# A change to a kernel

A Trainium2 kernel in Tile for eight cores. Each change is traced through the code before it is run; then its result is given, and at the end why.

## The inputs

From the reference program:

~~~python
kernel_name = 'mk_hybrid_d1_jaxref_r8_16f0fa'
~~~

The reference program's inputs, by name, type and shape, before any split over the cores:

~~~text
L0_attn_a_x: bfloat16 [8, 512, 128]
L0_attn_a_in_proj_w: bfloat16 [512, 128]
L0_attn_a_sel_proj_w: bfloat16 [2072, 128]
L0_attn_a_out_proj_w: bfloat16 [128, 512]
L0_attn_a_A_log: bfloat16 [8]
L0_attn_a_dt_bias: bfloat16 [8]
L0_attn_a_rms_weight: bfloat16 [512]
L0_attn_b_in_proj_w: bfloat16 [384, 128]
L0_attn_b_in_proj_b: bfloat16 [384]
L0_attn_b_out_proj_w: bfloat16 [128, 128]
L0_attn_b_out_proj_b: bfloat16 [128]
L0_ffn_weight: bfloat16 [128, 128]
L0_ffn_alpha: bfloat16 [1]
L0_ffn_bias: bfloat16 [128]
~~~

## The kernel

This version passes the check below.

~~~python
import math
import concourse.tile as tile
from concourse import mybir
F32 = mybir.dt.float32
BF16 = mybir.dt.bfloat16
AF = mybir.ActivationFunctionType
OP = mybir.AluOpType
AX = mybir.AxisListType
MM = OP.mult
NPE = 2
LAG = 3
def input_shard_spec() -> dict[str, tuple]:
    return {"L0_attn_a_x": (("core_a", "core_b", "hbm"), None, None)}
def kernel(tc: tile.TileContext, ins: dict, outs: list) -> None:
    nc = tc.nc
    V, S, G, T, Y = nc.vector, nc.scalar, nc.gpsimd, nc.tensor, nc.sync
    out = outs[0]
    x = ins["L0_attn_a_x"]
    win = ins["L0_attn_a_in_proj_w"]
    wsel = ins["L0_attn_a_sel_proj_w"]
    wout = ins["L0_attn_a_out_proj_w"]
    with (
        tc.sbuf_pool(name="sb", bufs=1) as sb,
        tc.sbuf_pool(name="wk", bufs=3) as wk,
        tc.psum_pool(name="pA", bufs=2) as pA,
        tc.psum_pool(name="pB", bufs=2) as pB,
        tc.psum_pool(name="pC", bufs=2) as pC,
        tc.psum_pool(name="pD", bufs=2) as pD,
    ):
        def ps(pool, shape, dtype=F32, name="p"):
            return pool.tile(shape, dtype, name=name, tag="p")
        S.preload_act_table_set("natural_log_exp_and_others")
        xa = sb.tile([128, 4, 128], BF16, name="xa")
        Y.dma_start(out=xa[:], in_=x[0].rearrange("(c p) d -> p c d", p=128))
        ws_n = sb.tile([24, 128], BF16, name="ws_n")
        Y.dma_start(out=ws_n[:], in_=wsel[2048:2072, :])
        dtb = sb.tile([128, 8], BF16, name="dtb")
        G.dma_start(out=dtb[:], in_=ins["L0_attn_a_dt_bias"][:].partition_broadcast(128))
        alog = sb.tile([128, 8], BF16, name="alog")
        G.dma_start(out=alog[:], in_=ins["L0_attn_a_A_log"][:].partition_broadcast(128))
        wu_n = sb.tile([128, 4, 128], BF16, name="wu_n")
        Y.dma_start(out=wu_n[:], in_=win.rearrange("(p b) d -> p b d", b=4))
        wc = sb.tile([128, 4, 2, 128], BF16, name="wc")
        wb = sb.tile([128, 4, 3, 128], BF16, name="wb")
        for hh in range(2):
            pr = slice(hh * 64, hh * 64 + 64)
            Y.dma_start(out=wc[pr], in_=wsel[1024:2048, :].rearrange("(g k i j) d -> k i g j d", k=2, i=64, j=2)[hh])
            Y.dma_start(out=wb[pr, :, 0:2], in_=wsel[0:1024, :].rearrange("(g k i j) d -> k i g j d", k=2, i=64, j=2)[hh])
        wo_n = sb.tile([128, 4, 128], BF16, name="wo_n")
        Y.dma_start(out=wo_n[:], in_=wout.rearrange("o (b p) -> o b p", p=128))
        xr = sb.tile([128, 4, 128], BF16, name="xr")
        Y.dma_start(out=xr[:], in_=x[0].rearrange("(p c) d -> p c d", c=4))
        vecs = sb.tile([8, 128], BF16, name="vecs")
        Y.dma_start(out=vecs[0:4], in_=ins["L0_attn_a_rms_weight"].rearrange("(a b) -> a b", b=128))
        Y.dma_start(out=vecs[4:7], in_=ins["L0_attn_b_in_proj_b"].rearrange("(a b) -> a b", b=128))
        Y.dma_start(out=vecs[7:8], in_=ins["L0_attn_b_out_proj_b"].rearrange("(a b) -> a b", b=128))
        wf_n = sb.tile([128, 128], BF16, name="wf_n")
        Y.dma_start(out=wf_n[:], in_=ins["L0_ffn_weight"][:, :])
        alpha = sb.tile([128, 1], BF16, name="alpha")
        Y.dma_start(out=alpha[:], in_=ins["L0_ffn_alpha"][:].partition_broadcast(128))
        fbias = sb.tile([128, 128], BF16, name="fbias")
        Y.dma_start(out=fbias[:], in_=ins["L0_ffn_bias"][:].partition_broadcast(128))
        bo_b = sb.tile([128, 128], BF16, name="bo_b")
        Y.dma_start(out=bo_b[:], in_=ins["L0_attn_b_out_proj_b"][:].partition_broadcast(128))
        wqkv_n = sb.tile([128, 3, 128], BF16, name="wqkv_n")
        Y.dma_start(out=wqkv_n[:], in_=ins["L0_attn_b_in_proj_w"].rearrange("(p b) d -> p b d", b=3))
        wbo_n = sb.tile([128, 128], BF16, name="wbo_n")
        Y.dma_start(out=wbo_n[:], in_=ins["L0_attn_b_out_proj_w"][:, :])
        onesb = sb.tile([128, 128], BF16, name="onesb")
        V.memset(onesb[:], 1.0)
        eps5 = sb.tile([128, 1], F32, name="eps5")
        V.memset(eps5[:], 1e-5)
        eps6 = sb.tile([128, 1], F32, name="eps6")
        V.memset(eps6[:], 1e-6)
        toff = sb.tile([128, 2, 32], F32, name="toff")
        V.memset(toff[:, 0], 0.0)
        V.memset(toff[:, 1], 0.25)
        TTa = sb.tile([128, 4, 128], BF16, name="TTa")
        V.memset(TTa[:], 0.0)
        TTb = sb.tile([128, 4, 128], BF16, name="TTb")
        V.memset(TTb[:], 0.0)
        idb = sb.tile([128, 128], BF16, name="idb")
        G.affine_select(out=idb[:], in_=onesb[:], pattern=[[-1, 128]], compare_op=OP.is_equal,
                        fill=0.0, base=0, channel_multiplier=1)
        tri = sb.tile([128, 128], BF16, name="tri")
        G.affine_select(out=tri[:], in_=onesb[:], pattern=[[1, 128]], compare_op=OP.is_ge,
                        fill=0.0, base=0, channel_multiplier=-1)
        sh1 = sb.tile([128, 128], BF16, name="sh1")
        G.affine_select(out=sh1[:], in_=onesb[:], pattern=[[-1, 128]], compare_op=OP.is_equal,
                        fill=0.0, base=-1, channel_multiplier=1)
        sh2 = sb.tile([128, 128], BF16, name="sh2")
        G.affine_select(out=sh2[:], in_=onesb[:], pattern=[[-1, 128]], compare_op=OP.is_equal,
                        fill=0.0, base=127, channel_multiplier=128)
        zm = sb.tile([128, 128], BF16, name="zm")
        bigp = sb.tile([128, 128], BF16, name="bigp")
        V.memset(bigp[:], 30000.0)
        G.affine_select(out=zm[:], in_=bigp[:], pattern=[[1, 128]], compare_op=OP.is_gt,
                        fill=0.0, base=0, channel_multiplier=-1)
        G.affine_select(out=zm[:], in_=zm[:], pattern=[[1, 128]], compare_op=OP.is_ge,
                        fill=-30000.0, base=0, channel_multiplier=-1)
        blk0 = sb.tile([128, 16], BF16, name="blk0")
        G.affine_select(out=blk0[:], in_=onesb[:, 0:16], pattern=[[-8, 16]], compare_op=OP.is_ge,
                        fill=0.0, base=0, channel_multiplier=1)
        blk = sb.tile([128, 16], BF16, name="blk")
        G.affine_select(out=blk[:], in_=blk0[:], pattern=[[8, 16]], compare_op=OP.is_ge,
                        fill=0.0, base=7, channel_multiplier=-1)
        oht = sb.tile([128, 8], BF16, name="oht")
        V.tensor_tensor(out=oht[:], in0=idb[:, 0:8], in1=idb[:, 8:16], op=OP.add)
        def layernorm(src, dst):
            st = wk.tile([128, 4, 6], F32, name="bnst")
            mv = wk.tile([128, 4, 2], F32, name="bnmv")
            for c in range(4):
                V.bn_stats(out=st[:, c], in_=src[:, c])
                V.bn_aggr(out=mv[:, c], in_=st[:, c])
            lnv = wk.tile([128, 4], F32, name="lnv")
            S.activation(lnv[:], mv[:, :, 1], AF.Ln, bias=eps5[:])
            rs = wk.tile([128, 4], F32, name="rs")
            S.activation(rs[:], lnv[:], AF.Exp, scale=-0.5)
            for c in range(4):
                V.tensor_scalar(out=dst[:, c], in0=src[:, c], scalar1=mv[:, c, 0:1],
                                scalar2=rs[:, c:c + 1], op0=OP.subtract, op1=MM)
        def transpose4(src, pool):
            p = ps(pool, [128, 4, 128], BF16)
            for c in range(4):
                T.transpose(p[:, c], src[:, c], idb[:])
            return p
        def sm(name, shape=(128, 4, 8), dt=F32):
            return sb.tile(list(shape), dt, name=name)
        bc8 = lambda t: t[:].unsqueeze(1).to_broadcast([128, 4, 8])
        z1 = sb.tile([128, 4, 128], BF16, name="z1")
        layernorm(xa, z1)
        aneg = sm("aneg", (128, 8))
        S.activation(aneg[:], alog[:], AF.Exp)
        wsT = sb.tile([128, 24], BF16, name="wsT")
        p = ps(pD, [128, 24], BF16)
        T.transpose(p[:], ws_n[:], idb[0:24, 0:24])
        S.copy(wsT[:], p[:])
        zT = sb.tile([128, 4, 128], BF16, name="zT")
        p = transpose4(z1, pD)
        V.tensor_copy(zT[:], p[:])
        psc = ps(pA, [128, 4, 24])
        for c in range(4):
            T.matmul(psc[:, c], zT[:, c], wsT[:], start=True, stop=True)
        ex = sm("ex", (128, 2, 4, 8))
        a0 = sm("a0")
        V.tensor_tensor(out=a0[:], in0=psc[:, :, 0:8], in1=bc8(dtb), op=OP.add)
        V.scalar_tensor_tensor(out=ex[:, 0], in0=a0[:], scalar=-1.0, in1=a0[:], op0=MM, op1=OP.min)
        V.tensor_scalar(out=ex[:, 1], in0=psc[:, :, 8:16], scalar1=-1.0, scalar2=80.0, op0=MM, op1=OP.min)
        ee = sm("ee", (128, 2, 4, 8))
        S.activation(ee[:], ex[:], AF.Exp)
        l1 = sm("l1")
        S.activation(l1[:], ee[:, 0], AF.Ln, bias=1.0)
        S.preload_act_table_set("trig_and_small")
        vv = sm("vv", (128, 3, 4, 8))
        V.scalar_tensor_tensor(out=vv[:, 0], in0=a0[:], scalar=0.0, in1=l1[:], op0=OP.max, op1=OP.add)
        V.tensor_tensor(out=vv[:, 1], in0=vv[:, 0], in1=psc[:, :, 16:24], op=MM)
        vh = sm("vh", (128, 2, 3, 4, 8), BF16)
        V.tensor_copy(vh[:, 0, 0:2], vv[:, 0:2])
        V.tensor_tensor(out=vh[:, 1, 0:2], in0=vv[:, 0:2], in1=vh[:, 0, 0:2], op=OP.subtract)
        pcum = ps(pC, [128, 2, 4, 8])
        for k in range(2):
            T.matmul(pcum[:], tri[:], vh[:, k, 0:2], start=(k == 0), stop=False, skip_group_check=True)
        for j in range(1, 4):
            for k in range(2):
                T.matmul(pcum[:, 1, j:4], onesb[:], vh[:, k, 1, 0:4 - j], start=False,
                         stop=(j == 3 and k == 1), skip_group_check=True)
        MAGIC = 12582912.0
        ya = sm("ya", (128, 2, 32))
        V.scalar_tensor_tensor(out=ya[:], in0=pcum[:, 1].rearrange("p c h -> p (c h)").unsqueeze(1).to_broadcast([128, 2, 32]),
                               scalar=1.0 / (2.0 * math.pi), in1=toff[:], op0=MM, op1=OP.add)
        kk = sm("kk", (128, 2, 32))
        V.tensor_scalar(out=kk[:], in0=ya[:], scalar1=MAGIC, scalar2=MAGIC, op0=OP.add, op1=OP.subtract)
        V.tensor_tensor(out=ya[:], in0=ya[:], in1=kk[:], op=OP.subtract)
        S.activation(TTa[:, :, 0:16].rearrange("p c (k h) -> p k c h", k=2),
                     ya[:].rearrange("p k (c h) -> p k c h", c=4), AF.Sin, scale=6.283185)
        S.preload_act_table_set("natural_log_exp_and_others")
        p = transpose4(TTa, pD)
        TRa = sb.tile([128, 4, 128], BF16, name="TRa")
        V.tensor_copy(TRa[:], p[:])
        tdr = nc.dram_tensor("trig_rows", [16, 512], BF16)
        Y.dma_start(out=tdr[:, :], in_=TRa[0:16].rearrange("p c t -> p (c t)"))
        trig = sb.tile([128, 8, 2, 512], BF16, name="trig")
        for h in range(NPE, 8):
            Y.dma_start(out=trig[:, h], in_=tdr[:, :].rearrange("(k h) t -> h k t", k=2)[h].partition_broadcast(128))
        lam = sm("lam")
        V.tensor_scalar(out=lam[:], in0=ee[:, 1], scalar1=1.0, scalar2=None, op0=OP.add)
        V.reciprocal(out=lam[:], in_=lam[:])
        gam = sm("gam")
        V.tensor_tensor(out=gam[:], in0=lam[:], in1=vv[:, 0], op=MM)
        V.tensor_tensor(out=vv[:, 2], in0=vv[:, 0], in1=gam[:], op=OP.subtract)
        V.tensor_copy(vh[:, 0, 2], vv[:, 2])
        V.tensor_tensor(out=vh[:, 1, 2], in0=vv[:, 2], in1=vh[:, 0, 2], op=OP.subtract)
        ptot = ps(pC, [128, 2, 4, 8])
        for k in range(2):
            T.matmul(ptot[:, 0], onesb[:], vh[:, k, 0], start=(k == 0), stop=False, skip_group_check=True)
        for k in range(2):
            T.matmul(ptot[:, 1], sh1[:], vh[:, k, 2], start=False, stop=False, skip_group_check=True)
            T.matmul(ptot[:, 1, 0:3], sh2[:], vh[:, k, 2, 1:4], start=False, stop=(k == 1), skip_group_check=True)
        cumA = sm("cumA")
        V.scalar_tensor_tensor(out=cumA[:], in0=pcum[:, 0], scalar=-1.0, in1=bc8(aneg), op0=MM, op1=MM)
        V.tensor_copy(TTb[:, :, 0:8], cumA[:])
        V.tensor_tensor(out=TTb[:, :, 8:16], in0=cumA[:], in1=TTb[:, :, 0:8], op=OP.subtract)
        p = transpose4(TTb, pD)
        TRb = sb.tile([128, 4, 128], BF16, name="TRb")
        V.tensor_copy(TRb[:], p[:])
        ww = sm("ww", (128, 2, 4, 8))
        V.tensor_tensor(out=ww[:, 0], in0=gam[:], in1=ptot[:, 1], op=OP.add)
        V.tensor_copy(ww[:, 1], gam[:])
        V.tensor_scalar(out=ww[:], in0=ww[:], scalar1=1e-18, scalar2=None, op0=OP.max)
        lw = sm("lw", (128, 2, 4, 8))
        S.activation(lw[:], ww[:], AF.Ln)
        rr = sm("rr")
        V.tensor_tensor(out=rr[:], in0=lw[:, 1], in1=lw[:, 0], op=OP.subtract)
        bs = sm("bs")
        V.tensor_tensor(out=bs[:], in0=lw[:, 0], in1=cumA[:], op=OP.subtract)
        dec = sm("dec", (128, 3, 4, 8))
        V.scalar_tensor_tensor(out=dec[:, 2], in0=ptot[:, 0], scalar=-1.0, in1=bc8(aneg), op0=MM, op1=MM)
        V.tensor_tensor(out=dec[:, 0], in0=dec[:, 2], in1=bs[:], op=OP.add)
        V.tensor_copy(dec[:, 1], cumA[:])
        edec = sm("edec", (128, 3, 4, 8))
        S.activation(edec[:], dec[:], AF.Exp)
        wq = sm("wq", (128, 2, 4, 8))
        V.tensor_tensor(out=wq[:], in0=TTa[:, :, 0:16].rearrange("p c (k h) -> p k c h", k=2),
                        in1=edec[:, 0].unsqueeze(1).to_broadcast([128, 2, 4, 8]), op=MM)
        V.tensor_scalar(out=wb[:, :, 2], in0=wb[:, :, 0], scalar1=-1.0, scalar2=None, op0=MM)
        AT = sb.tile([128, 8, 3, 128], BF16, name="AT")
        for h in range(8):
            g, k = h // 2, (h % 2) * 64
            p = ps(pB, [128, 2, 128])
            T.matmul(p[:], wc[k:k + 64, g, 0], wb[k:k + 64, g, 0:2], start=True, stop=False)
            T.matmul(p[:], wc[k:k + 64, g, 1], wb[k:k + 64, g, 1:3], start=False, stop=True)
            S.copy(AT[:, h, 0:2], p[:])
            V.tensor_scalar(out=AT[:, h, 2], in0=p[:, 1], scalar1=-1.0, scalar2=None, op0=MM)
        wuT = sb.tile([128, 128, 4], BF16, name="wuT")
        p = transpose4(wu_n, pD)
        V.tensor_copy(wuT[:].rearrange("d p b -> d b p"), p[:])
        u = sb.tile([128, 4, 512], BF16, name="u")
        for c in range(4):
            p = ps(pA, [128, 512])
            T.matmul(p[:], zT[:, c], wuT[:].rearrange("d p b -> d (p b)"), start=True, stop=True)
            S.copy(u[:, c], p[:])
        uq = sb.tile([128, 2, 3, 512], BF16, name="uq")
        Q = sb.tile([128, 3, 2, 512], BF16, name="Q")
        for c in range(3):
            for k in range(2):
                G.tensor_tensor(out=uq[:, k, c].rearrange("p (h q) -> p h q", h=8),
                                in0=u[:, c].rearrange("p (h q) -> p h q", h=8),
                                in1=wq[:, k, c].unsqueeze(2).to_broadcast([128, 8, 64]), op=MM)
                p = ps(pA, [128, 512])
                T.matmul(p[:], z1[:, c], uq[:, k, c], start=True, stop=True)
                if c == 0:
                    S.copy(Q[:, c, k], p[:])
                else:
                    tmp = wk.tile([128, 512], F32, name="qtmp")
                    G.tensor_tensor(out=tmp[:].rearrange("p (h q) -> p h q", h=8),
                                    in0=Q[:, c - 1, k].rearrange("p (h q) -> p h q", h=8),
                                    in1=edec[:, 2, c].unsqueeze(2).to_broadcast([128, 8, 64]), op=MM)
                    V.tensor_tensor(out=Q[:, c, k], in0=p[:], in1=tmp[:], op=OP.add)
        yd = sb.tile([128, 4, 8, 64], BF16, name="yd")
        yo = sb.tile([128, 3, 8, 64], BF16, name="yo")
        yT = sb.tile([128, 4, 512], BF16, name="yT")
        yq = sb.tile([128, 4, 512], BF16, name="yq")
        PRs = {}
        def decay(h):
            DM = wk.tile([128, 4, 128], BF16, name="DM")
            for c in range(4):
                V.tensor_scalar(out=DM[:, c], in0=zm[:], scalar1=rr[:, c, h:h + 1], scalar2=0.0,
                                op0=OP.add, op1=OP.min)
            pe = ps(pC, [128, 4, 128])
            T.matmul(pe[:], oht[:, h:h + 1].to_broadcast([128, 128]), TRb[:], start=True, stop=False)
            T.matmul(pe[:], idb[:], DM[:], start=False, stop=True)
            E = wk.tile([128, 4, 128], BF16, name="E")
            for c in range(4):
                S.activation(E[:, c], pe[:, c], AF.Exp, bias=bs[:, c, h:h + 1])
            return E
        def rotate(h):
            zz = wk.tile([128, 2, 4, 128], BF16, name="zz")
            for k in range(2):
                if h < NPE:
                    p = ps(pA, [128, 4, 128])
                    T.matmul(p[:], idb[:, k * 8 + h:k * 8 + h + 1].to_broadcast([128, 128]), TRa[:],
                             start=True, stop=True)
                    V.tensor_tensor(out=zz[:, k], in0=zT[:], in1=p[:], op=MM)
                else:
                    V.tensor_tensor(out=zz[:, k], in0=zT[:], in1=trig[:, h, k].rearrange("p (c t) -> p c t", c=4), op=MM)
            PR = sb.tile([128, 2, 4, 128], BF16, name=f"PR{h}")
            p = ps(pB, [128, 4, 128])
            T.matmul(p[:], AT[:, h, 0], zz[:, 0], start=True, stop=False)
            T.matmul(p[:], AT[:, h, 2], zz[:, 1], start=False, stop=True)
            S.copy(PR[:, 0], p[:])
            p = ps(pB, [128, 4, 128])
            T.matmul(p[:], AT[:, h, 0], zz[:, 1], start=True, stop=False)
            T.matmul(p[:], AT[:, h, 1], zz[:, 0], start=False, stop=True)
            S.copy(PR[:, 1], p[:])
            PRs[h] = PR
            return zz, PR
        def inner(h, zz, PR, E):
            pg = ps(pC, [128, 4, 128])
            for c in range(4):
                T.matmul(pg[:, c], zz[:, 0, c], PR[:, 0, c], start=True, stop=False)
                T.matmul(pg[:, c], zz[:, 1, c], PR[:, 1, c], start=False, stop=True)
            M = wk.tile([128, 4, 128], BF16, name="M")
            V.tensor_tensor(out=M[:], in0=pg[:], in1=E[:], op=MM)
            py = ps(pD, [128, 4, 64])
            for c in range(4):
                T.matmul(py[:, c], M[:, c], u[:, c, h * 64:h * 64 + 64], start=True, stop=True)
            S.copy(yd[:, :, h], py[:])
        def off(h):
            PR = PRs[h]
            py = ps(pA, [128, 3, 64])
            hs = slice(h * 64, h * 64 + 64)
            for c in range(3):
                T.matmul(py[:, c], PR[:, 0, c + 1], Q[:, c, 0, hs], start=True, stop=False)
                T.matmul(py[:, c], PR[:, 1, c + 1], Q[:, c, 1, hs], start=False, stop=True)
            V.tensor_tensor(out=yo[:, :, h], in0=py[:],
                            in1=edec[:, 1, 1:4, h:h + 1].to_broadcast([128, 3, 64]), op=MM)
        def ytrans(b):
            p = ps(pD, [128, 4, 128])
            for c in range(4):
                T.matmul(p[:, c], yd[:, c, 2 * b:2 * b + 2].rearrange("p h q -> p (h q)"), idb[:],
                         start=True, stop=(c == 0), skip_group_check=True)
                if c:
                    T.matmul(p[:, c], yo[:, c - 1, 2 * b:2 * b + 2].rearrange("p h q -> p (h q)"), idb[:],
                             start=False, stop=True, skip_group_check=True)
            V.tensor_copy(yT[:, b].rearrange("p (c t) -> p c t", c=4), p[:])
            if b == 3:
                S.activation(yq[:, b].rearrange("p (c t) -> p c t", c=4), p[:], AF.Square)
            else:
                G.tensor_tensor(out=yq[:, b], in0=yT[:, b], in1=yT[:, b], op=MM)
        for h in range(8 + LAG):
            if h < 8:
                E = decay(h)
                zz, PR = rotate(h)
                inner(h, zz, PR, E)
            if h >= LAG:
                off(h - LAG)
                if (h - LAG) % 2 == 1:
                    ytrans((h - LAG) // 2)
        p = ps(pD, [128, 8], BF16)
        T.transpose(p[:], vecs[:], idb[0:8, 0:8])
        vecT = sb.tile([128, 8], F32, name="vecT")
        V.tensor_copy(vecT[:], p[:])
        p = transpose4(wo_n, pD)
        woT = sb.tile([128, 4, 128], BF16, name="woT")
        for b in range(4):
            V.tensor_scalar(out=woT[:, b], in0=p[:, b], scalar1=vecT[:, b:b + 1], scalar2=None, op0=MM)
        aw = sb.tile([128, 128], F32, name="aw")
        asum = sb.tile([128, 1], F32, name="asum")
        S.activation(aw[:], wf_n[:], AF.Abs, accum_out=asum[:])
        onesf = sb.tile([128, 128], F32, name="onesf")
        G.memset(onesf[:], 1.0)
        p = ps(pD, [128, 1])
        T.matmul(p[:], onesf[:], asum[:], start=True, stop=True)
        thr = sb.tile([128, 2], F32, name="thr")
        V.tensor_scalar(out=thr[:, 0:1], in0=p[:], scalar1=1.0 / 16384.0, scalar2=0.7, op0=MM, op1=MM)
        V.tensor_scalar(out=thr[:, 1:2], in0=thr[:, 0:1], scalar1=-1.0, scalar2=None, op0=MM)
        tn = sb.tile([128, 2, 128], BF16, name="tn")
        V.tensor_scalar(out=tn[:, 0], in0=wf_n[:], scalar1=thr[:, 0:1], scalar2=None, op0=OP.is_gt)
        V.tensor_scalar(out=tn[:, 1], in0=wf_n[:], scalar1=thr[:, 1:2], scalar2=None, op0=OP.is_lt)
        tern = sb.tile([128, 128], BF16, name="tern")
        V.tensor_tensor(out=tern[:], in0=tn[:, 0], in1=tn[:, 1], op=OP.subtract)
        V.tensor_scalar(out=tern[:], in0=tern[:], scalar1=alpha[:], scalar2=None, op0=MM)
        p = ps(pD, [128, 128], BF16)
        T.transpose(p[:], tern[:], idb[:])
        wtT = sb.tile([128, 128], BF16, name="wtT")
        V.tensor_copy(wtT[:], p[:])
        p = ps(pD, [128, 3, 128], BF16)
        for b in range(3):
            T.transpose(p[:, b], wqkv_n[:, b], idb[:])
        wqkvT = sb.tile([128, 128, 3], BF16, name="wqkvT")
        V.tensor_copy(wqkvT[:].rearrange("d p b -> d b p"), p[:])
        wqkvF = wqkvT[:].rearrange("d p b -> d (p b)")
        wvT = sb.tile([128, 8, 16], BF16, name="wvT")
        G.tensor_copy(wvT[:], wqkvF[:, 256:384].rearrange("p (h d) -> p d h", d=8))
        wbo_p = sb.tile([128, 8, 16], BF16, name="wbo_p")
        G.tensor_copy(wbo_p[:], wbo_n[:].rearrange("p (h d) -> p d h", d=8))
        p = ps(pD, [128, 2, 128], BF16)
        T.transpose(p[:, 0], wbo_n[:], idb[:])
        T.transpose(p[:, 1], wbo_p[:].rearrange("p d h -> p (d h)"), idb[:])
        wboT = sb.tile([128, 2, 128], BF16, name="wboT")
        V.tensor_copy(wboT[:], p[:])
        bvb = sb.tile([128, 128], BF16, name="bvb")
        V.tensor_copy(bvb[:], vecT[:, 6:7].to_broadcast([128, 128]))
        p = ps(pD, [128, 128])
        T.matmul(p[:], bvb[:], wboT[:, 0], start=True, stop=True)
        bof = sb.tile([128, 128], F32, name="bof")
        V.tensor_tensor(out=bof[:], in0=p[:], in1=bo_b[:], op=OP.add)
        fb4 = lambda: fbias[:].unsqueeze(1).to_broadcast([128, 4, 128])
        pss = ps(pC, [128, 4])
        pa = ps(pB, [128, 4, 128])
        for b in range(4):
            for c in range(4):
                lw_ = yT[:, b].rearrange("p (t c) -> p c t", c=4)[:, c]
                lq_ = yq[:, b].rearrange("p (t c) -> p c t", c=4)[:, c]
                T.matmul(pa[:, c], lw_, woT[:, b], start=(b == 0 and c == 0), stop=(b == 3 and c == 3), skip_group_check=True)
                T.matmul(pss[:, c:c + 1], lq_, onesb[:, 0:1], start=(b == 0 and c == 0), stop=(b == 3 and c == 3), skip_group_check=True)
        l2 = sb.tile([128, 4], F32, name="l2")
        S.activation(l2[:], pss[:], AF.Ln, bias=eps6[:], scale=1.0 / 512.0)
        r2 = sb.tile([128, 4], F32, name="r2")
        S.activation(r2[:], l2[:], AF.Exp, scale=-0.5)
        x1 = sb.tile([128, 4, 128], F32, name="x1")
        for c in range(4):
            V.scalar_tensor_tensor(out=x1[:, c], in0=pa[:, c], scalar=r2[:, c:c + 1], in1=xr[:, c],
                                   op0=MM, op1=OP.add)
        def ffn(src, dst):
            sbias = wk.tile([128, 4, 128], F32, name="sbias")
            G.tensor_tensor(out=sbias[:], in0=src[:], in1=fb4(), op=OP.add)
            z = wk.tile([128, 4, 128], BF16, name="zf")
            layernorm(src, z)
            p = transpose4(z, pD)
            zt = wk.tile([128, 4, 128], BF16, name="ztf")
            V.tensor_copy(zt[:], p[:])
            p = ps(pA, [128, 4, 128])
            for c in range(4):
                T.matmul(p[:, c], zt[:, c], wtT[:], start=True, stop=True)
            V.tensor_tensor(out=dst[:], in0=p[:], in1=sbias[:], op=OP.add)
        x2 = sb.tile([128, 4, 128], BF16, name="x2")
        ffn(x1, x2)
        x2r = sb.tile([128, 512], BF16, name="x2r")
        grp = [list(range(8))]
        with tc.collective(replica_groups=grp, shared_outs=[x2r[:]], sems=1) as cc:
            (recv,) = cc.sems
            inc = cc.remote_dma_broadcast_einops(
                x2r[:], x2[:].rearrange("p c d -> p (c d)"), remote_sem=recv,
                rearrange="R (S i) f -> S (R i) f")
            cc.wait_inc(recv, inc, acquire=[x2r[:]])
        x2v = x2r[:].rearrange("p (c d) -> p c d", c=4)
        z3 = sb.tile([128, 4, 128], BF16, name="z3")
        layernorm(x2v, z3)
        x2b = sb.tile([128, 4, 128], F32, name="x2b")
        G.tensor_tensor(out=x2b[:], in0=x2v, in1=bof[:].unsqueeze(1).to_broadcast([128, 4, 128]), op=OP.add)
        p = transpose4(z3, pD)
        z3D = sb.tile([128, 8, 2, 64], BF16, name="z3D")
        V.tensor_copy(z3D[:, :, 0].rearrange("p s (c i) -> p c s i", c=4), p[:].rearrange("p c (s i) -> p c s i", s=8))
        S.copy(z3D[:, :, 1].rearrange("p s (c i) -> p c s i", c=4), p[:].rearrange("p c (s i) -> p c s i", s=8))
        qT = sb.tile([128, 4, 128], BF16, name="qT")
        kT = sb.tile([128, 8, 64], BF16, name="kT")
        p = ps(pA, [128, 512])
        T.matmul(p[:], wqkvF[:, 0:128], z3D[:, :, 0], start=True, stop=True)
        S.activation(qT[:].rearrange("p a b -> p (a b)"), p[:], AF.Identity, bias=vecT[:, 4:5])
        p = ps(pA, [128, 512])
        T.matmul(p[:], wqkvF[:, 128:256], z3D[:, :, 0], start=True, stop=True)
        V.tensor_scalar(out=kT[:].rearrange("p a b -> p (a b)"), in0=p[:], scalar1=vecT[:, 5:6], scalar2=None, op0=OP.add)
        v = sb.tile([128, 8, 128], BF16, name="v")
        for half in range(2):
            p = ps(pB, [128, 4, 128])
            for q in range(4):
                s = half * 4 + q
                T.matmul(p[:, q], z3D[:, s].rearrange("p a b -> p (a b)"),
                         wvT[:], start=True, stop=True)
            S.copy(v[:, half * 4:half * 4 + 4], p[:])
        psS = ps(pC, [128, 4, 8, 16])
        for j in range(4):
            pr = wk.tile([128, 8, 2, 64], BF16, name="pr", bufs=4)
            V.tensor_tensor(out=pr[:], in0=qT[:, j].rearrange("p (a b) -> p a b", a=2).unsqueeze(1).to_broadcast([128, 8, 2, 64]),
                            in1=kT[:].unsqueeze(2).to_broadcast([128, 8, 2, 64]), op=MM)
            for s in range(8):
                T.matmul(psS[:, j, s], pr[:, s].rearrange("p a b -> p (a b)"), blk[:], start=True, stop=True)
        mx = sb.tile([128, 4, 16], F32, name="mx")
        V.tensor_reduce(out=mx[:], in_=psS[:].rearrange("p j s h -> p j h s"), axis=AX.X, op=OP.max)
        sd = sb.tile([128, 4, 8, 16], F32, name="sd")
        V.tensor_tensor(out=sd[:], in0=psS[:], in1=mx[:].unsqueeze(2).to_broadcast([128, 4, 8, 16]), op=OP.subtract)
        es = sb.tile([128, 4, 8, 16], BF16, name="es")
        S.activation(es[:], sd[:], AF.Exp, scale=1.0 / math.sqrt(8.0))
        psum = ps(pB, [128, 4, 16])
        for s in range(8):
            T.matmul(psum[:], idb[:], es[:, :, s], start=(s == 0), stop=(s == 7))
        rsum = sb.tile([128, 4, 16], F32, name="rsum")
        V.reciprocal(out=rsum[:], in_=psum[:])
        rsb = sb.tile([128, 4, 16], BF16, name="rsb")
        V.tensor_copy(rsb[:], rsum[:])
        pb = sb.tile([128, 4, 8, 16], BF16, name="pb")
        V.tensor_tensor(out=pb[:], in0=es[:], in1=rsb[:].unsqueeze(2).to_broadcast([128, 4, 8, 16]), op=MM)
        pT = ps(pD, [128, 4, 128])
        for j in range(4):
            pv = wk.tile([128, 8, 8, 16], BF16, name="pv", bufs=4)
            V.tensor_tensor(out=pv[:], in0=v[:].rearrange("p s (d h) -> p s d h", d=8),
                            in1=pb[:, j].unsqueeze(2).to_broadcast([128, 8, 8, 16]), op=MM)
            for s in range(8):
                T.matmul(pT[:, j], pv[:, s].rearrange("p d h -> p (d h)"), idb[:], start=(s == 0), stop=(s == 7))
        aT = sb.tile([128, 4, 8, 16], BF16, name="aT")
        S.copy(aT[:].rearrange("p c s i -> p s c i"), pT[:].rearrange("p j (s c i) -> p (j s) c i", s=2, c=4))
        p = ps(pA, [128, 4, 128])
        for c in range(4):
            T.matmul(p[:, c], aT[:, c].rearrange("p s i -> p (s i)"), wboT[:, 1], start=True, stop=True)
        x3 = sb.tile([128, 4, 128], F32, name="x3")
        V.tensor_tensor(out=x3[:], in0=p[:], in1=x2b[:], op=OP.add)
        x4 = sb.tile([128, 4, 128], BF16, name="x4")
        ffn(x3, x4)
        every = sb.tile([128, 8, 512], BF16, name="every")
        with tc.collective(replica_groups=grp, shared_outs=[every[:]], sems=1) as cc:
            (recv,) = cc.sems
            inc = cc.remote_dma_broadcast_einops(
                every[:], x4[:].rearrange("p c d -> p (c d)"), remote_sem=recv, repeat="R p f -> S p R f")
            cc.wait_inc(recv, inc, acquire=[every[:]])
        for s in range(8):
            eng = (Y, S)[s % 2]
            eng.dma_start(out=out[s].rearrange("(r i c) d -> i r (c d)", r=8, i=16),
                          in_=every[s * 16:(s + 1) * 16])
~~~

## The check

Each version is built for the chip and then run in the instruction-level simulator with its race detector on. The run must end, and the outputs must be finite and agree with the reference within bounds. A version can fail by a data race, a semaphore race, a deadlock, NaN or inf, wrong values, a read of memory that it has not written, or a refusal by the build. The simulator fills memory that was never written with NaN and refuses most reads of bytes that still belong to an earlier tile. Tile gives a tile its slot at its first write; tiles of one tag take their slots in the order in which the code first writes them, while other ready work may be reordered; a deadlock over slots is found when the kernel is built.

## Change 1, to the kernel above

~~~diff
--- before.py
+++ after.py
@@ -91,12 +91,10 @@
         sh2 = sb.tile([128, 128], BF16, name="sh2")
         G.affine_select(out=sh2[:], in_=onesb[:], pattern=[[-1, 128]], compare_op=OP.is_equal,
                         fill=0.0, base=127, channel_multiplier=128)
-        zm = sb.tile([128, 128], BF16, name="zm")
-        bigp = sb.tile([128, 128], BF16, name="bigp")
-        V.memset(bigp[:], 30000.0)
-        G.affine_select(out=zm[:], in_=bigp[:], pattern=[[1, 128]], compare_op=OP.is_gt,
-                        fill=0.0, base=0, channel_multiplier=-1)
-        G.affine_select(out=zm[:], in_=zm[:], pattern=[[1, 128]], compare_op=OP.is_ge,
+        um = sb.tile([128, 128], BF16, name="um")
+        zerob = sb.tile([128, 128], BF16, name="zerob")
+        V.memset(zerob[:], 0.0)
+        G.affine_select(out=um[:], in_=zerob[:], pattern=[[1, 128]], compare_op=OP.is_ge,
                         fill=-30000.0, base=0, channel_multiplier=-1)
         blk0 = sb.tile([128, 16], BF16, name="blk0")
         G.affine_select(out=blk0[:], in_=onesb[:, 0:16], pattern=[[-8, 16]], compare_op=OP.is_ge,
@@ -106,6 +104,13 @@
                         fill=0.0, base=7, channel_multiplier=-1)
         oht = sb.tile([128, 8], BF16, name="oht")
         V.tensor_tensor(out=oht[:], in0=idb[:, 0:8], in1=idb[:, 8:16], op=OP.add)
+        ohd = sb.tile([128, 8], BF16, name="ohd")
+        V.tensor_copy(ohd[:, 0:2], oht[:, 0:2])
+        V.tensor_tensor(out=ohd[:, 2:8], in0=oht[:, 2:8], in1=oht[:, 0:6], op=OP.subtract)
+        pEs = [ps(pA, [128, 4, 128], name=f"pE{k}") for k in range(2)]
+        for k in range(2):
+            T.matmul(pEs[k][:], idb[:], um[:].unsqueeze(1).to_broadcast([128, 4, 128]), start=True, stop=False,
+                     skip_group_check=True)
         def layernorm(src, dst):
             st = wk.tile([128, 4, 6], F32, name="bnst")
             mv = wk.tile([128, 4, 2], F32, name="bnmv")
@@ -136,7 +141,9 @@
         T.transpose(p[:], ws_n[:], idb[0:24, 0:24])
         S.copy(wsT[:], p[:])
         zT = sb.tile([128, 4, 128], BF16, name="zT")
-        p = transpose4(z1, pD)
+        p = ps(pD, [128, 4, 128], BF16)
+        for c in range(4):
+            ztr = T.transpose(p[:, c], z1[:, c], idb[:])
         V.tensor_copy(zT[:], p[:])
         psc = ps(pA, [128, 4, 24])
         for c in range(4):
@@ -150,7 +157,6 @@
         S.activation(ee[:], ex[:], AF.Exp)
         l1 = sm("l1")
         S.activation(l1[:], ee[:, 0], AF.Ln, bias=1.0)
-        S.preload_act_table_set("trig_and_small")
         vv = sm("vv", (128, 3, 4, 8))
         V.scalar_tensor_tensor(out=vv[:, 0], in0=a0[:], scalar=0.0, in1=l1[:], op0=OP.max, op1=OP.add)
         V.tensor_tensor(out=vv[:, 1], in0=vv[:, 0], in1=psc[:, :, 16:24], op=MM)
@@ -173,7 +179,10 @@
         V.tensor_tensor(out=ya[:], in0=ya[:], in1=kk[:], op=OP.subtract)
         S.activation(TTa[:, :, 0:16].rearrange("p c (k h) -> p k c h", k=2),
                      ya[:].rearrange("p k (c h) -> p k c h", c=4), AF.Sin, scale=6.283185)
-        S.preload_act_table_set("natural_log_exp_and_others")
+        reload = S.preload_act_table_set("natural_log_exp_and_others")
+        tc.keep_in_program_order(reload)
+        rest = tc.issue_after(reload.ins)
+        rest.__enter__()
         p = transpose4(TTa, pD)
         TRa = sb.tile([128, 4, 128], BF16, name="TRa")
         V.tensor_copy(TRa[:], p[:])
@@ -203,81 +212,80 @@
         p = transpose4(TTb, pD)
         TRb = sb.tile([128, 4, 128], BF16, name="TRb")
         V.tensor_copy(TRb[:], p[:])
-        ww = sm("ww", (128, 2, 4, 8))
-        V.tensor_tensor(out=ww[:, 0], in0=gam[:], in1=ptot[:, 1], op=OP.add)
-        V.tensor_copy(ww[:, 1], gam[:])
+        ww = sm("ww")
+        V.tensor_tensor(out=ww[:], in0=gam[:], in1=ptot[:, 1], op=OP.add)
+        nd = sm("nd")
         V.tensor_scalar(out=ww[:], in0=ww[:], scalar1=1e-18, scalar2=None, op0=OP.max)
-        lw = sm("lw", (128, 2, 4, 8))
+        lw = sm("lw")
         S.activation(lw[:], ww[:], AF.Ln)
-        rr = sm("rr")
-        V.tensor_tensor(out=rr[:], in0=lw[:, 1], in1=lw[:, 0], op=OP.subtract)
+        V.tensor_tensor(out=nd[:], in0=gam[:], in1=ww[:], op=OP.subtract)
         bs = sm("bs")
-        V.tensor_tensor(out=bs[:], in0=lw[:, 0], in1=cumA[:], op=OP.subtract)
+        V.tensor_tensor(out=bs[:], in0=lw[:], in1=cumA[:], op=OP.subtract)
         dec = sm("dec", (128, 3, 4, 8))
         V.scalar_tensor_tensor(out=dec[:, 2], in0=ptot[:, 0], scalar=-1.0, in1=bc8(aneg), op0=MM, op1=MM)
         V.tensor_tensor(out=dec[:, 0], in0=dec[:, 2], in1=bs[:], op=OP.add)
         V.tensor_copy(dec[:, 1], cumA[:])
         edec = sm("edec", (128, 3, 4, 8))
         S.activation(edec[:], dec[:], AF.Exp)
-        wq = sm("wq", (128, 2, 4, 8))
+        wq = sm("wq", (128, 2, 4, 8), BF16)
         V.tensor_tensor(out=wq[:], in0=TTa[:, :, 0:16].rearrange("p c (k h) -> p k c h", k=2),
                         in1=edec[:, 0].unsqueeze(1).to_broadcast([128, 2, 4, 8]), op=MM)
+        etot = sm("etot", dt=BF16)
+        V.tensor_copy(etot[:], edec[:, 2])
         V.tensor_scalar(out=wb[:, :, 2], in0=wb[:, :, 0], scalar1=-1.0, scalar2=None, op0=MM)
         AT = sb.tile([128, 8, 3, 128], BF16, name="AT")
-        for h in range(8):
-            g, k = h // 2, (h % 2) * 64
-            p = ps(pB, [128, 2, 128])
-            T.matmul(p[:], wc[k:k + 64, g, 0], wb[k:k + 64, g, 0:2], start=True, stop=False)
-            T.matmul(p[:], wc[k:k + 64, g, 1], wb[k:k + 64, g, 1:3], start=False, stop=True)
-            S.copy(AT[:, h, 0:2], p[:])
-            V.tensor_scalar(out=AT[:, h, 2], in0=p[:, 1], scalar1=-1.0, scalar2=None, op0=MM)
-        wuT = sb.tile([128, 128, 4], BF16, name="wuT")
+        with tc.issue_after(ztr.ins):
+            for h in range(8):
+                g, k = h // 2, (h % 2) * 64
+                p = ps(pB, [128, 2, 128])
+                T.matmul(p[:], wc[k:k + 64, g, 0], wb[k:k + 64, g, 0:2], start=True, stop=False)
+                T.matmul(p[:], wc[k:k + 64, g, 1], wb[k:k + 64, g, 1:3], start=False, stop=True)
+                S.copy(AT[:, h, 0:2], p[:])
+                V.tensor_scalar(out=AT[:, h, 2], in0=p[:, 1], scalar1=-1.0, scalar2=None, op0=MM)
+        wuT = sb.tile([128, 4, 128], BF16, name="wuT")
         p = transpose4(wu_n, pD)
-        V.tensor_copy(wuT[:].rearrange("d p b -> d b p"), p[:])
+        V.tensor_copy(wuT[:], p[:])
         u = sb.tile([128, 4, 512], BF16, name="u")
-        for c in range(4):
-            p = ps(pA, [128, 512])
-            T.matmul(p[:], zT[:, c], wuT[:].rearrange("d p b -> d (p b)"), start=True, stop=True)
+        def uproj(c):
+            p = ps(pC, [128, 512])
+            T.matmul(p[:], zT[:, c], wuT[:].rearrange("d b p -> d p b"), start=True, stop=True)
             S.copy(u[:, c], p[:])
         uq = sb.tile([128, 2, 3, 512], BF16, name="uq")
         Q = sb.tile([128, 3, 2, 512], BF16, name="Q")
-        for c in range(3):
+        h8 = lambda ap: ap.rearrange("p (h q) -> p h q", h=8)
+        def qstate(c):
             for k in range(2):
-                G.tensor_tensor(out=uq[:, k, c].rearrange("p (h q) -> p h q", h=8),
-                                in0=u[:, c].rearrange("p (h q) -> p h q", h=8),
+                V.tensor_tensor(out=h8(uq[:, k, c]), in0=h8(u[:, c]),
                                 in1=wq[:, k, c].unsqueeze(2).to_broadcast([128, 8, 64]), op=MM)
-                p = ps(pA, [128, 512])
-                T.matmul(p[:], z1[:, c], uq[:, k, c], start=True, stop=True)
-                if c == 0:
-                    S.copy(Q[:, c, k], p[:])
-                else:
-                    tmp = wk.tile([128, 512], F32, name="qtmp")
-                    G.tensor_tensor(out=tmp[:].rearrange("p (h q) -> p h q", h=8),
-                                    in0=Q[:, c - 1, k].rearrange("p (h q) -> p h q", h=8),
-                                    in1=edec[:, 2, c].unsqueeze(2).to_broadcast([128, 8, 64]), op=MM)
-                    V.tensor_tensor(out=Q[:, c, k], in0=p[:], in1=tmp[:], op=OP.add)
+                p = ps(pC, [128, 512])
+                T.matmul(p[:], z1[:, c], uq[:, k, c], start=True, stop=(c == 0))
+                if c:
+                    tmp = wk.tile([128, 512], BF16, name="qtmp")
+                    V.tensor_tensor(out=h8(tmp[:]), in0=h8(Q[:, c - 1, k]),
+                                    in1=etot[:, c].unsqueeze(2).to_broadcast([128, 8, 64]), op=MM)
+                    T.matmul(p[:], idb[:], tmp[:], start=False, stop=True)
+                S.copy(Q[:, c, k], p[:])
         yd = sb.tile([128, 4, 8, 64], BF16, name="yd")
         yo = sb.tile([128, 3, 8, 64], BF16, name="yo")
         yT = sb.tile([128, 4, 512], BF16, name="yT")
         yq = sb.tile([128, 4, 512], BF16, name="yq")
         PRs = {}
         def decay(h):
-            DM = wk.tile([128, 4, 128], BF16, name="DM")
-            for c in range(4):
-                V.tensor_scalar(out=DM[:, c], in0=zm[:], scalar1=rr[:, c, h:h + 1], scalar2=0.0,
-                                op0=OP.add, op1=OP.min)
-            pe = ps(pC, [128, 4, 128])
-            T.matmul(pe[:], oht[:, h:h + 1].to_broadcast([128, 128]), TRb[:], start=True, stop=False)
-            T.matmul(pe[:], idb[:], DM[:], start=False, stop=True)
+            pe = pEs[h % 2]
+            T.matmul(pe[:], ohd[:, h:h + 1].to_broadcast([128, 128]), TRb[:], start=False, stop=True,
+                     skip_group_check=True)
             E = wk.tile([128, 4, 128], BF16, name="E")
             for c in range(4):
                 S.activation(E[:, c], pe[:, c], AF.Exp, bias=bs[:, c, h:h + 1])
+            for c in range(4):
+                G.scalar_tensor_tensor(out=E[:, c], in0=idb[:], scalar=nd[:, c, h:h + 1], in1=E[:, c],
+                                       op0=MM, op1=OP.add)
             return E
         def rotate(h):
             zz = wk.tile([128, 2, 4, 128], BF16, name="zz")
             for k in range(2):
                 if h < NPE:
-                    p = ps(pA, [128, 4, 128])
+                    p = ps(pC, [128, 4, 128])
                     T.matmul(p[:], idb[:, k * 8 + h:k * 8 + h + 1].to_broadcast([128, 128]), TRa[:],
                              start=True, stop=True)
                     V.tensor_tensor(out=zz[:, k], in0=zT[:], in1=p[:], op=MM)
@@ -307,7 +315,7 @@
             S.copy(yd[:, :, h], py[:])
         def off(h):
             PR = PRs[h]
-            py = ps(pA, [128, 3, 64])
+            py = ps(pD, [128, 3, 64])
             hs = slice(h * 64, h * 64 + 64)
             for c in range(3):
                 T.matmul(py[:, c], PR[:, 0, c + 1], Q[:, c, 0, hs], start=True, stop=False)
@@ -331,7 +339,12 @@
             if h < 8:
                 E = decay(h)
                 zz, PR = rotate(h)
+                if h == 0:
+                    for c in range(4):
+                        uproj(c)
                 inner(h, zz, PR, E)
+            if 0 < h < 4:
+                qstate(h - 1)
             if h >= LAG:
                 off(h - LAG)
                 if (h - LAG) % 2 == 1:
@@ -497,3 +510,4 @@
             eng = (Y, S)[s % 2]
             eng.dma_start(out=out[s].rearrange("(r i c) d -> i r (c d)", r=8, i=16),
                           in_=every[s * 16:(s + 1) * 16])
+        rest.__exit__(None, None, None)
~~~

### Trace

1. The hunks, in order.
   - Masks: `zm`, `bigp` go; `um`, `zerob` come (SBUF, 256 B per partition each).
   - `ohd` [128, 8] and `pEs`: two [128, 4, 128] F32 tiles from pool `pA`, tag "p", each one 2 KiB bank, first written by a matmul with `start=True`.
   - `transpose4(z1, pD)` is written out, to keep `ztr`.
   - The preload of "trig_and_small" goes.
   - `reload` with `keep_in_program_order`, and an `issue_after` entered by hand and left at the end.
   - `ww`, `lw` shrink to [128, 4, 8]; `rr` goes; `nd` comes; `wq` becomes BF16; `etot` comes.
   - The `AT` loop is under `issue_after(ztr.ins)`; `wuT` is laid out as [128, 4, 128].
   - `uproj`, `qstate` become functions, their PSUM moved `pA` to `pC`.
   - `decay` uses `pEs[h % 2]`, plus a GpSimd diagonal fix; `rotate` moves `pA` to `pC`, `off` moves `pA` to `pD`.
   - The head loop calls `uproj` at h = 0 and `qstate(h - 1)` at h = 1..3.

2. Mask. The old `zm` was +30000 for t > s, 0 at t = s, -30000 below; `um` is 0 for t >= s and -30000 below. `zerob` is filled by `V.memset(zerob[:], 0.0)` before `affine_select` reads it. No other `zm` reader is left, because the `DM` block is removed too.

3. `ohd`. Columns 0:2 copy `oht`; columns 2:8 are `oht[:, 2:8] - oht[:, 0:6]`. Head 0 adds row 0 to bank 0; head 2 adds row 2 minus row 0; head 6 adds row 6 minus row 4. The sums telescope to mask + row h. The one `start=True` is the mask matmul, so bits set there make every `start=False` add, as the Trainium skill's PSUM page states for flags without `first_mm`. ScalarE reads between do not touch the bits. Values close provided the bank stays private to `pEs`.

4. Is the bank private, and who else wants it? The pool is `tc.psum_pool(name="pA", bufs=2)`, and `ps` passes `tag="p"` for every tile, so `name=f"pE{k}"` does not make a separate set of slots. `pA` has exactly two slots. In code order the writes of tag "p" in `pA` now are: pE0 (mask matmul, k = 0), pE1 (k = 1), then `psc = ps(pA, [128, 4, 24])`, which is an unchanged context line. After that come the `p` and `ffn` tiles at the tail.

5. Life of pE0. It is accessed by `decay(0)`, 2, 4 and 6; its release depends on all of its accessors, the last being the four `S.activation(E[:, c], pe[:, c], AF.Exp, ...)` of h = 6. pE1 is held until h = 7. So `psc`, the third tile of two slots, gets a slot only after `decay(6)` has read pE0, or `decay(7)` pE1.

6. What does `decay(6)` need? Its matmul reads `TRb`. `TRb` is copied from the transpose of `TTb`; `TTb` takes `cumA`; `cumA` reads `pcum[:, 0]`; `pcum` is made from `vh[:, k, 0:2]`; `vh` from `vv`; `vv[:, 0]` from `a0` and `l1`; and `V.tensor_tensor(out=a0[:], in0=psc[:, :, 0:8], ...)` reads `psc`. Even `decay(0)` needs that chain.

7. Does anything break the ring? One possibility: `psc` written before pE1. The mask matmuls need only `idb` and `um`, and stand earlier in the code; tiles of one tag are first written in code order, so `psc` cannot overtake either. Another: a spare bank. The pools take 2 + 2 + 2 + 2 = 8 banks, all that PSUM has, and `bufs=2` fixes `pA` anyway. A third: the diff moves `psc`. It moves `uproj`, `qstate`, `rotate` and `off` out of `pA`, but no hunk has a minus line on `psc`. The ring is psc slot -> release of pE0 -> `decay(6)` -> `TRb` -> `pcum` -> `vv` -> `psc`; pE1 gives the same ring through `decay(7)`.

8. Remaining places. Diagonal: E at t = s is exp(bs + cumA) = `ww`, plus `nd = gam - ww`, giving `gam`, which the old `min(rr, 0)` also gave where gam <= ww. `nd` is written by `V.tensor_tensor` before `decay`; its GpSimd operands `idb`, `nd`, `E` are all SBUF, so the no-PSUM rule holds.

9. `wuT` read as "d b p -> d p b" gives the same column order p*4 + b as before. `qstate(c)` for c = 0, 1, 2 runs after `uproj` 0..3 at h = 0; `off(0)` first comes at h = 3, after `qstate(2)`. So all of `Q` is written ahead of its first read by `off` in code. In `qstate` the `idb` times `tmp` matmul accumulates into an open group started on the same bank; `stop=(c == 0)` matches the absent second matmul.

10. Pools otherwise. `off` in `pD` sits with the `py` of `inner` and `ytrans`; each is drained by one copy, and none is held over the loop. `pC` takes `pcum`, `ptot`, then `rotate`, `uproj`, `pg`, `qstate`, and at the tail `pss` and `psS`; `pcum` and `ptot` are drained by `ya`, `cumA`, `ww` and `dec` before any of those is needed. Only `pEs` are long-lived.

11. Ordering helpers. `issue_after(reload.ins)` makes later ScalarE work follow the reload; the reload follows Sin if program order is kept, and Sin does not read anything made later. `ztr` depends on `z1` and `idb` only, so the `AT` edge adds no cycle. Without the trig preload, a load for Sin is left to the compiler's pass that puts one before each activation needing it; the inside of `keep_in_program_order` is not printed, and nothing is concluded from it.

12. Weighing. The arithmetic of the running exponent and of the diagonal closes, and the operands looked at are legal. The slot ring of steps 4 to 7 holds on every schedule: two `pA` slots are taken by `pE0` and `pE1` before `psc`, and neither can be freed without `psc`. The scheduler should find no slot for `psc` while the kernel is built, ahead of any simulated value or race. The forecast is a deadlock over PSUM slots at build.

Verdict before the run: it deadlocks (chance of passing: 3 in 100).

### Result

The version was refused by the build.

~~~text
ValueError: I-379: Engine Pool is invalid for TensorScalarPtr instruction. Must be DVE. A scalar_tensor_tensor runs only on the Vector engine (DVE), and the compiler refuses the program. Use nc.vector.scalar_tensor_tensor
~~~

## Trying a fix

The message rejects a `scalar_tensor_tensor` on Pool. The change adds `G.scalar_tensor_tensor(out=E[:, c], ...)` in `decay`; the other calls of that operation are on `V`. Step 8 checked only that its operands are in SBUF. A repair that keeps this operation has to run it on the Vector engine; the operands stay. The message names no slot, yet the ring of steps 4 to 7 is also in the code: `pE0` and `pE1` hold both `pA` slots until `decay(6)` and `decay(7)`, whose `TRb` depends on `psc`, the third `pA` tile. Moving `psc` to `pB` breaks it: there it comes first, and its readers `a0`, `ex` and `vv[:, 1]` need no later `pB` tile. A third `pA` buffer would make nine banks of PSUM's eight.

~~~diff
--- before.py
+++ after.py
@@ -146,5 +146,5 @@
             ztr = T.transpose(p[:, c], z1[:, c], idb[:])
         V.tensor_copy(zT[:], p[:])
-        psc = ps(pA, [128, 4, 24])
+        psc = ps(pB, [128, 4, 24])
         for c in range(4):
             T.matmul(psc[:, c], zT[:, c], wsT[:], start=True, stop=True)
@@ -279,5 +279,5 @@
                 S.activation(E[:, c], pe[:, c], AF.Exp, bias=bs[:, c, h:h + 1])
             for c in range(4):
-                G.scalar_tensor_tensor(out=E[:, c], in0=idb[:], scalar=nd[:, c, h:h + 1], in1=E[:, c],
+                V.scalar_tensor_tensor(out=E[:, c], in0=idb[:], scalar=nd[:, c, h:h + 1], in1=E[:, c],
                                        op0=MM, op1=OP.add)
             return E
~~~

The Vector engine accepts the operation with a [128, 1] F32 scalar and in-place `E`. With `psc` in `pB`, `pA` holds only the two masks until the tail, and the `AT` tiles can follow once `psc` is read; PSUM stays at eight banks. The remaining risks are the ordering helpers, whose inside is not printed, the automatic Sin table load, and the BF16 rounding of `wq`, `etot` and `tmp`. The arithmetic closes, so a pass is likely. Chance of passing: 87 in 100.

The patched version passed the check.

The pass confirms that the build takes both hunks and the values agree; it was not run on a chip. The patch cures the refusal and gives up Pool's share of the diagonal fix. The `psc` move was not tested alone, so the run does not prove the slot ring.

## Why change 1 failed

The rule comes from the message: this operation belongs to the Vector engine, wherever its operands lie. Before the change every call of it was on `V`, and `decay` gave the Pool engine nothing to do. For the ring, the rule is that a tile may not wait for a slot whose holders' last readers depend on that tile; before the change no `pA` tile outlived its own stage.

On a chip. The build refuses this version, so no program exists and nothing reaches a chip.

The trace in hindsight. Step 8 went wrong. It tested the added instruction with "its GpSimd operands `idb`, `nd`, `E` are all SBUF, so the no-PSUM rule holds", which checks where the operands lie, and assumed that Pool has the operation itself. Step 12 then called the operands legal. The printed code gave a warning: before the change `G` had been given only `affine_select`, `tensor_tensor`, `memset`, `tensor_copy` and DMAs.

Step 12's forecast is therefore wrong too: the build reported the illegal instruction, not a deadlock over slots.

Step 10 has a slip that decides nothing. It says that each `pD` tile of `off`, `inner` and `ytrans` is drained by one copy, but `off` drains its `py` with a multiply, and the tile of `ytrans(3)` is read twice, by `V.tensor_copy` and by `S.activation` with `AF.Square`.

The ring of steps 4 to 7 stands on a recount. The patched version does not have it, since `psc` is in `pB`. A build with the ring but without the illegal instruction was not run, and the message does not say whether the refusal came before slots were given out.

To carry over. When a change issues an operation on an engine that the kernel never used for it, check that the engine has that operation, not only that its operands lie in reachable memory. A `scalar_tensor_tensor` belongs on the Vector engine. A refusal names one fault: a slot ring found by counting deserves its own repair even where the message is silent about it.
